# Attention pass re-pipelined across PE, ACT and DVE: group loop order, score and one-hot buffers, and removal of the second row transpose

A Trainium2 kernel in raw Bass, reviewed for correctness before it was run.

## The reference

~~~python
import numpy as np
import jax
import jax.numpy as jnp
def _softmax(x, axis=-1):
    return jax.nn.softmax(x, axis=axis)
def _gelu(x):
    return jax.nn.gelu(x, approximate=True)
def _silu(x):
    return jax.nn.silu(x)
def _sigmoid(x):
    return jax.nn.sigmoid(x)
def _layernorm(x, axis=-1, eps=1e-05):
    m = jnp.mean(x, axis=axis, keepdims=True)
    v = jnp.var(x, axis=axis, keepdims=True)
    return (x - m) / jnp.sqrt(v + eps)
def _scatter_add(tgt, idx, src, axis=0):
    return tgt.at[idx].add(src)
def _segment_sum(src, seg, n):
    return jax.ops.segment_sum(src, seg, n)
kernel_name = 'mk_gnn_resnorm_d4_gnn_r8_5e50b2'
def setup_inputs(seed: int=0):
    np.random.seed(seed)
    _w = jnp.asarray
    def _rec_inputs():
        import jax
        import jax.numpy as jnp
        _gk = jax.random.key(seed)
        x = -0.0005121 + 1.001 * jax.random.normal(jax.random.fold_in(_gk, 1), (12500, 64), jnp.float32)
        src = jax.random.randint(jax.random.fold_in(_gk, 2), (200000,), 0, 12500, jnp.int32)
        dst = jax.random.randint(jax.random.fold_in(_gk, 3), (200000,), 0, 12500, jnp.int32)
        _o = jnp.argsort(dst, stable=True)
        src = src[_o]
        dst = dst[_o]
        edge_attr_16 = -0.00010739 + 0.99994 * jax.random.normal(jax.random.fold_in(_gk, 12), (200000, 16), jnp.float32)
        edge_type_32 = jax.random.randint(jax.random.fold_in(_gk, 14), (200000,), 0, 32, jnp.int32)
        edge_weight = jax.random.uniform(jax.random.fold_in(_gk, 15), (200000,), jnp.float32, 0.0, 0.999998)
        return (x, src, dst, edge_attr_16, edge_type_32, edge_weight)
    x, src, dst, edge_attr_16, edge_type_32, edge_weight = _rec_inputs()
    def _L0_gnn_setup():
        import jax, jax.numpy as jnp
        import numpy as np
        N, D, E, DE, DG, H, DOUT = (6250, 64, 100000, 16, 64, 256, 64)
        def mish(x):
            return x * jnp.tanh(jax.nn.softplus(x))
        key = jax.random.key(seed)
        ks = jax.random.split(key, 8)
        return {'nodes': jax.random.normal(ks[0], (N, D), dtype=jnp.float32), 'edges': jax.random.normal(ks[1], (E, DE), dtype=jnp.float32), 'globals_': jax.random.normal(ks[2], (1, DG), dtype=jnp.float32), 'senders': jax.random.randint(ks[3], (E,), 0, N, dtype=jnp.int32), 'receivers': jax.random.randint(ks[4], (E,), 0, N, dtype=jnp.int32), 'We_kernel': jax.random.normal(ks[5], (DE, D), dtype=jnp.float32) * (1.0 / np.sqrt(DE)), 'We_bias': jnp.zeros((D,), dtype=jnp.float32), 'epsilon': jnp.zeros((1, 1), dtype=jnp.float32), 'W1': jax.random.normal(ks[6], (D + DG, H), dtype=jnp.float32) * (1.0 / np.sqrt(D + DG)), 'b1': jnp.zeros((H,), dtype=jnp.float32), 'W2': jax.random.normal(ks[7], (H, DOUT), dtype=jnp.float32) * (1.0 / np.sqrt(H)), 'b2': jnp.zeros((DOUT,), dtype=jnp.float32)}
    _L0_gnn_all = _L0_gnn_setup()
    _L0_gnn_in = {k: v for k, v in _L0_gnn_all.items() if k in ('globals_', 'We_kernel', 'We_bias', 'epsilon', 'W1', 'b1', 'W2', 'b2')}
    del _L0_gnn_all
    def _L1_gnn_setup():
        import jax, jax.numpy as jnp
        import numpy as np
        K_HOPS = 2
        key = jax.random.key(seed)
        k1, k2, k3, k4 = jax.random.split(key, 4)
        N, E, D_IN, D_OUT = (6250, 100000, 64, 64)
        x = jax.random.normal(k1, (N, D_IN), dtype=jnp.float32)
        edge_index = jax.random.randint(k2, (2, E), 0, N, dtype=jnp.int64)
        edge_weights = jax.random.uniform(k3, (E,), dtype=jnp.float32)
        weight = jax.random.normal(k4, (D_OUT, D_IN), dtype=jnp.float32) * (1.0 / np.sqrt(D_IN))
        bias = jnp.zeros((D_OUT,), dtype=jnp.float32)
        return {'x': x, 'edge_index': edge_index, 'edge_weights': edge_weights, 'weight': weight, 'bias': bias}
    _L1_gnn_all = _L1_gnn_setup()
    _L1_gnn_in = {k: v for k, v in _L1_gnn_all.items() if k in ('weight', 'bias')}
    del _L1_gnn_all
    def _L2_gnn_setup():
        import jax, jax.numpy as jnp
        import numpy as np
        N_NODES = 6250
        N_EDGES = 100000
        D = 64
        EPS = 1e-05
        key = jax.random.key(seed)
        k1, k2, k3 = jax.random.split(key, 3)
        z = jax.random.normal(k1, (N_NODES, D), dtype=jnp.float32)
        src = jax.random.randint(k2, (N_EDGES,), 0, N_NODES)
        dst = jax.random.randint(k3, (N_EDGES,), 0, N_NODES)
        gamma = jnp.ones((D,), dtype=jnp.float32)
        beta = jnp.zeros((D,), dtype=jnp.float32)
        return {'z': z, 'src': src, 'dst': dst, 'gamma': gamma, 'beta': beta}
    _L2_gnn_all = _L2_gnn_setup()
    _L2_gnn_in = {k: v for k, v in _L2_gnn_all.items() if k in ('gamma', 'beta')}
    del _L2_gnn_all
    def _L3_gnn_setup():
        import jax, jax.numpy as jnp
        import numpy as np
        N_NODES = 12500
        N_EDGES = 125000
        IN_F = 64
        OUT_F = 64
        N_REL = 32
        N_BASES = 30
        key = jax.random.key(seed)
        k = jax.random.split(key, 8)
        node_features = jax.random.normal(k[0], (N_NODES, IN_F), dtype=jnp.float32)
        senders = jax.random.randint(k[1], (N_EDGES,), 0, N_NODES, dtype=jnp.int32)
        receivers = jax.random.randint(k[2], (N_EDGES,), 0, N_NODES, dtype=jnp.int32)
        relation_types = jax.random.randint(k[3], (N_EDGES,), 0, N_REL, dtype=jnp.int32)
        basis = jax.random.normal(k[4], (N_BASES, IN_F, OUT_F), dtype=jnp.float32) * 0.01
        coeff = jax.random.normal(k[5], (N_REL, N_BASES), dtype=jnp.float32) * 0.01
        self_weight = jax.random.normal(k[6], (IN_F, OUT_F), dtype=jnp.float32) * 0.01
        bias = jnp.zeros((OUT_F,), dtype=jnp.float32)
        return {'node_features': node_features, 'senders': senders, 'receivers': receivers, 'relation_types': relation_types, 'basis': basis, 'coeff': coeff, 'self_weight': self_weight, 'bias': bias}
    _L3_gnn_all = _L3_gnn_setup()
    _L3_gnn_in = {k: v for k, v in _L3_gnn_all.items() if k in ('basis', 'coeff', 'self_weight', 'bias')}
    del _L3_gnn_all
    return {'x': x, 'src': src, 'dst': dst, 'edge_attr_16': edge_attr_16, 'edge_type_32': edge_type_32, 'edge_weight': edge_weight, 'L0_gnn_globals_': _L0_gnn_in['globals_'], 'L0_gnn_We_kernel': _L0_gnn_in['We_kernel'], 'L0_gnn_We_bias': _L0_gnn_in['We_bias'], 'L0_gnn_epsilon': _L0_gnn_in['epsilon'], 'L0_gnn_W1': _L0_gnn_in['W1'], 'L0_gnn_b1': _L0_gnn_in['b1'], 'L0_gnn_W2': _L0_gnn_in['W2'], 'L0_gnn_b2': _L0_gnn_in['b2'], 'L1_gnn_weight': _L1_gnn_in['weight'], 'L1_gnn_bias': _L1_gnn_in['bias'], 'L2_gnn_gamma': _L2_gnn_in['gamma'], 'L2_gnn_beta': _L2_gnn_in['beta'], 'L3_gnn_basis': _L3_gnn_in['basis'], 'L3_gnn_coeff': _L3_gnn_in['coeff'], 'L3_gnn_self_weight': _L3_gnn_in['self_weight'], 'L3_gnn_bias': _L3_gnn_in['bias']}
def reference(x, src, dst, edge_attr_16, edge_type_32, edge_weight, L0_gnn_globals_, L0_gnn_We_kernel, L0_gnn_We_bias, L0_gnn_epsilon, L0_gnn_W1, L0_gnn_b1, L0_gnn_W2, L0_gnn_b2, L1_gnn_weight, L1_gnn_bias, L2_gnn_gamma, L2_gnn_beta, L3_gnn_basis, L3_gnn_coeff, L3_gnn_self_weight, L3_gnn_bias):
    import jax
    import jax.numpy as jnp
    def _L0_gnn_ref(nodes, edges, globals_, senders, receivers, We_kernel, We_bias, epsilon, W1, b1, W2, b2):
        import jax, jax.numpy as jnp
        import numpy as np
        N, D, E, DE, DG, H, DOUT = (6250, 64, 100000, 16, 64, 256, 64)
        def mish(x):
            return x * jnp.tanh(jax.nn.softplus(x))
        num_nodes = nodes.shape[-2]
        sent = jnp.take(nodes, senders, axis=0)
        edge_feat = mish(sent + edges @ We_kernel + We_bias)
        aggr = jax.ops.segment_sum(edge_feat, receivers, num_segments=num_nodes)
        nodes = (1.0 + epsilon) * nodes + aggr
        glob = jnp.repeat(globals_, num_nodes, axis=-2)
        nodes = jnp.concatenate([nodes, glob], axis=-1)
        hidden = mish(nodes @ W1 + b1)
        out = hidden @ W2 + b2
        return out
    def _L1_gnn_ref(x, edge_index, edge_weights, weight, bias):
        import jax, jax.numpy as jnp
        import numpy as np
        K_HOPS = 2
        N = x.shape[0]
        self_loops = jnp.arange(N, dtype=edge_index.dtype)
        src = jnp.concatenate([edge_index[0], self_loops])
        dst = jnp.concatenate([edge_index[1], self_loops])
        ones = jnp.ones(src.shape[0], dtype=x.dtype)
        deg = jax.ops.segment_sum(ones, dst, num_segments=N)
        deg_inv_sqrt = jnp.where(deg > 0, jax.lax.rsqrt(deg), 0.0)
        norm = deg_inv_sqrt[src] * deg_inv_sqrt[dst]
        h = x
        for _ in range(K_HOPS):
            msg = h[src] * norm[:, None]
            h = jax.ops.segment_sum(msg, dst, num_segments=N)
        return h @ weight.T + bias
    def _L2_gnn_ref(z, src, dst, gamma, beta):
        import jax, jax.numpy as jnp
        import numpy as np
        N_NODES = 6250
        N_EDGES = 100000
        D = 64
        EPS = 1e-05
        n = z.shape[0]
        z_src = z[src]
        z_dst = z[dst]
        e = jax.nn.relu(jnp.sum(z_src * z_dst, axis=-1))
        e_max = jax.ops.segment_max(e, dst, num_segments=n)
        e_exp = jnp.exp(e - e_max[dst])
        denom = jax.ops.segment_sum(e_exp, dst, num_segments=n)
        alpha = e_exp / denom[dst]
        h = jax.ops.segment_sum(alpha[:, None] * z_src, dst, num_segments=n)
        mean = jnp.mean(h, axis=0)
        var = jnp.var(h, axis=0)
        h = (h - mean) * jax.lax.rsqrt(var + EPS) * gamma + beta
        return jax.nn.relu(h)
    def _L3_gnn_ref(node_features, senders, receivers, relation_types, basis, coeff, self_weight, bias):
        import jax, jax.numpy as jnp
        import numpy as np
        N_NODES = 12500
        N_EDGES = 125000
        IN_F = 64
        OUT_F = 64
        N_REL = 32
        N_BASES = 30
        num_nodes = node_features.shape[0]
        n_edges = senders.shape[0]
        rel_weights = jnp.einsum('rb,bio->rio', coeff, basis)
        src_features = node_features[senders]
        seg_ids = receivers * N_REL + relation_types
        agg = jax.ops.segment_sum(src_features, seg_ids, num_segments=num_nodes * N_REL)
        agg = agg.reshape(num_nodes, N_REL, node_features.shape[1])
        aggregated = jnp.einsum('nri,rio->no', agg, rel_weights)
        ones = jnp.ones((n_edges,), dtype=node_features.dtype)
        in_degree = jax.ops.segment_sum(ones, receivers, num_segments=num_nodes)
        in_degree = jnp.maximum(in_degree, 1.0)
        out = aggregated / in_degree[:, None]
        out = out + node_features @ self_weight
        out = out + bias
        return out
    edge_index = jnp.stack([src, dst])
    x = _layernorm(x + _L0_gnn_ref(x, edge_attr_16, L0_gnn_globals_, src, dst, L0_gnn_We_kernel, L0_gnn_We_bias, L0_gnn_epsilon, L0_gnn_W1, L0_gnn_b1, L0_gnn_W2, L0_gnn_b2), axis=-1)
    x = _layernorm(x + _L1_gnn_ref(x, edge_index, edge_weight, L1_gnn_weight, L1_gnn_bias), axis=-1)
    x = _layernorm(x + _L2_gnn_ref(x, src, dst, L2_gnn_gamma, L2_gnn_beta), axis=-1)
    x = _layernorm(x + _L3_gnn_ref(x, src, dst, edge_type_32, L3_gnn_basis, L3_gnn_coeff, L3_gnn_self_weight, L3_gnn_bias), axis=-1)
    return x
_drawn_inputs = setup_inputs
def setup_inputs(seed=0):
    import zlib
    import numpy as np
    out = dict(_drawn_inputs(seed))
    spreads = {'L0_gnn_We_bias': (0.0, 0.1),
     'L0_gnn_b1': (0.0, 0.304),
     'L0_gnn_b2': (0.0, 0.288),
     'L1_gnn_bias': (0.0, 0.1),
     'L2_gnn_gamma': (1.0, 0.2),
     'L2_gnn_beta': (0.0, 0.1),
     'L3_gnn_bias': (0.0, 0.1)}
    factors = {'L3_gnn_basis': 8.0, 'L3_gnn_coeff': 8.0}
    for name, (base, spread) in spreads.items():
        noise = np.random.default_rng([zlib.crc32(name.encode()), seed]).standard_normal(out[name].shape)
        drawn = base * np.exp(spread * noise) if base else spread * noise
        out[name] = jnp.asarray(drawn.astype(out[name].dtype))
    for name, factor in factors.items():
        out[name] = (out[name] * factor).astype(out[name].dtype)
    return out
~~~

## The kernel before

This version passed the check below.

Parts that the change does not touch are left out, as marked.

~~~python
from contextlib import ExitStack
import concourse.bass as bass
from concourse import mybir
F32 = mybir.dt.float32
I32 = mybir.dt.int32
ALU = mybir.AluOpType
ACT = mybir.ActivationFunctionType
AX = mybir.AxisListType.X
P = 128
N, E, D = 12500, 200000, 64
DE = 16
H = 256
NREL, NBASE = 32, 30
EPS = 1e-5
TINY = 1e-30
MISH_CAP = 10.0
C = 8
GE = P * C
NG = -(-E // GE)
TAIL = E - (NG - 1) * GE
TAILP = TAIL // C
R = 4
NI = NG // R
HG = NG // 2
W = 128
M1 = D + 1
CB = 7
NB = -(-N // P)
NCH = NB // CB
CW = CB * P
CD = CB * D
NP = NB * P
NACC = NP + W
LASTN = N - (NB - 1) * P
NPAD = NP - N
HALF = CW // 2
YW = NREL * D
assert NI * R == NG and HG * 2 == NG and NB == NCH * CB and TAILP * C == TAIL and R % 2 == 0
MESSAGES, HOP1, HOP2, ATTENTION, RELATIONS = range(5)
class Steps:
    def __init__(self, eng, sem):
        self.eng, self.sem, self.done, self.at, self.index, self.per = eng, sem, 0, 0, 0, 0
    def turn(self, index, per):
        self.index, self.per, self.at = index, per, 0
    def link(self, ins):
        ins.then_inc(self.sem, 1)
        self.at += 1
        self.eng.wait_ge(self.sem, self.index * self.per + (self.done + self.at))
    def end(self, turns):
        assert self.at == self.per, (self.at, self.per)
        self.done += turns * self.per
        self.index, self.per, self.at = 0, 0, 0
def gnn(nc, a, out, stop=9):
    with ExitStack() as ctx:
        def sb(name, shape, dt=F32):
            return ctx.enter_context(nc.sbuf_tensor(name, shape, dt))
        def sem(name):
            return ctx.enter_context(nc.semaphore(name))
        def psum(name, cols):
            return ctx.enter_context(nc.psum_tensor(name, [P, cols], F32))
        def scratch(name, shape, dt=F32):
            return nc.dram_tensor(name, shape, dt, kind="Internal").ap()
# ... lines 63 to 118 left out
        msg_v, msg_u = [third(tmp_flat, j) for j in range(2)], [third(hid_flat, j) for j in range(2)]
        msg_n, msg_r = third(tmp_flat, 2), third(hid_flat, 2)
        def blocks(t):
            return t.rearrange("p (b d) -> p b d", d=D)
        S2, T2, H2 = psum("S2", 1024), psum("T2", 1024), psum("H2", 1024)
        A1, O1 = psum("A1", 512), psum("O1", 512)
        names = """pool_const iota_ready small_loaded edges_loaded x_loaded pads_ready dve_steps
            weights_zero matrices_ready setup_pe setup_dve index_stored rel_index_ready group_ready group_stored
            group_loaded relw_ready relw_stored relw_loaded
            gather_started onehot_ready window_summed acc_added extra_ready extra_summed
            score_extra_ready score_extra_summed attrs_turned attrs_copied attrs_mixed exp_in exp_out msg_ready
            rows_turned rows_copied scored scores_read
            again_turned again_copied inverse_in inverse_out log_done root_log
            init_staged init_turned init_copied zeros_ready zero_copied x_final out_stored
            act_started pe_started dve_started root_in root_out product_ready low_copied high_copied y_free bn_sum_ready bn_summed""".split()
        s = {n: sem(n) for n in names}
        idx_ready = [sem(f"idx_ready{k}") for k in range(R)]
        gathered = [sem(f"gathered{k}") for k in range(R)]
        attr_loaded = [sem(f"attr_loaded{k}") for k in range(R)]
        y_stored = [sem(f"y_stored{k}") for k in range(2)]
        st = {p: {n: sem(f"stage{p}_{n}") for n in ["acc_copied", "hidden", "capped", "exp", "mish", "counts", "product", "staged",
                                                    "stage_free", "turned", "taken", "stored"]} for p in range(5)}
        block = ctx.enter_context(nc.Block())
        def table_chunk(p, it):
            return table[p].rearrange("(i b p) d -> i p b d", b=CB, p=P)[bass.ds(it, 1)].rearrange(
# ... lines 144 to 146 left out
        def acc_chunk(m, it):
            return acc[0:m, bass.ds(it * CW, CW)]
        def acc_total(p):
            return (p + 1) * NG + R
        src_v = src_index.rearrange("(g p c) -> g p c", p=P, c=C)
# ... lines 152 to 154 left out
        ROOTS = {MESSAGES: 0, HOP2: NCH, "bn": 2 * NCH, ATTENTION: 2 * NCH + 1, RELATIONS: 3 * NCH + 1}
        SMALL_LOADS = 3 * C + 2 + 2 + 1 + 4 + 3
        def group_values(eng, g, words):
            most = (N, NP // W, NG * NP // W, NG * NP // W)
            return [eng.value_load(grow[0:1, bass.ds(g * 4 + j, 1)], min_val=0, max_val=most[j]) for j in words]
# ... lines 160 to 162 left out
        def _(sp):
# ... lines 164 to 192 left out
            def edge_pass(p, view):
                attributes = p == MESSAGES
                for k in range(R):
                    if p:
                        sp.wait_ge(gathered[k], p * NI * C * 16)
                    if p == RELATIONS and k == 0:
                        sp.wait_ge(s["index_stored"], 32)
# ... lines 200 to 202 left out
                with sp.Fori(0, NI - 2) as it:
                    for k in range(R):
                        sp.wait_ge(gathered[k], it * (C * 16) + (p * NI + 1) * (C * 16))
                        sp.dma_start(idx[:, k, :], one(view, it * R + (R + k))).then_inc(idx_ready[k], 16)
                        if attributes:
                            sp.wait_ge(s["attrs_turned"], it * R + (k + 1))
                            sp.dma_start(attrs[:, k, :], one(attr_v, it * R + (R + k))).then_inc(attr_loaded[k], 16)
                for k in range(R):
                    g = NG - R + k
                    sp.wait_ge(gathered[k], (p * NI + NI - 1) * (C * 16))
                    sp.dma_start(idx[:, k, :], view[g]).then_inc(idx_ready[k], 16)
                    if attributes:
# ... lines 215 to 236 left out
            if stop >= 3:
                sp.sem_inc(s["y_free"], 2)
                y_rows = table[RELATIONS].rearrange("(n p r) d -> n p (r d)", p=P, r=NREL)
                with sp.Fori(0, NCH) as it:
                    for b in range(CB):
# ... lines 242 to 244 left out
                        for c in ([b - 1] if 0 < b < CB - 1 else [b - 1, b] if b else []):
                            before = sum(x % 2 == c % 2 for x in range(CB))
                            sp.wait_ge(y_stored[c % 2], it * (16 * before) + 16 * (c // 2 + 1))
                            sp.sem_inc(s["y_free"], 1)
                edge_pass(RELATIONS, rel_v)
# ... lines 250 to 257 left out
        def _(pool):
            pool.iota(prod[:, 0, :].bitcast(I32), pattern=[[1, W]], base=0, channel_multiplier=0).then_inc(
                s["iota_ready"], 1)
            pool.memset(ident[:, :], 0.0).then_inc(s["pool_const"], 1)
            pool.memset(valid[:, :], 1.0).then_inc(s["pool_const"], 1)
            pool.memset(prod[:, 1, :], 1.0).then_inc(s["pool_const"], 1)
# ... lines 264 to 270 left out
            def edge_pass(p, tab):
                with pool.Fori(0, NI) as it:
                    for k in range(R):
                        pool.wait_ge(s["acc_added"], it * R + (p * NG + k + 1))
                        pool.wait_ge(idx_ready[k], it * 16 + (p * NI + 1) * 16)
                        pool.sem_inc(s["gather_started"], 1)
                        for c in range(C):
# ... lines 278 to 289 left out
        def _(act):
# ... lines 291 to 314 left out
            with act.Fori(0, NCH) as it:
                act.activation(stage[:, :], xn[:, bass.ds(it * CB, CB), :].rearrange("p b d -> p (b d)"),
                               ACT.Copy).then_inc(s["init_staged"], 1)
                act.wait_ge(s["init_turned"], it + 1)
                act.sem_inc(s["act_started"], 1)
                act.activation(acc_chunk(D, it), H2[0:D, 0:CW], ACT.Identity, bias=0.0,
                               scale=cols[0:D, 3:4]).then_inc(s["init_copied"], 1)
            def root(out_, in_, value):
                act.wait_ge(s["root_in"], value)
                act.activation(out_, in_, ACT.Ln).then_inc(s["root_log"], 1)
                act.wait_ge(s["root_log"], value)
                act.activation(out_, out_, ACT.Exp, scale=-0.5).then_inc(s["root_out"], 1)
            def reciprocal(out_, in_, value):
                act.activation(out_, in_, ACT.Ln, bias=cols[:, 6:7]).then_inc(s["log_done"], 1)
                act.wait_ge(s["log_done"], value)
                act.activation(out_, out_, ACT.Exp, scale=-1.0).then_inc(s["inverse_out"], 1)
            def ring_loop(ahead, now):
                ahead(0, 0)
                with act.Fori(0, NI - 1) as it:
                    for k in range(R):
                        ahead(it * R + (k + 1), k + 1)
                        now(it * R + k)
                for k in range(R):
                    if k < R - 1:
                        ahead(NG - R + k + 1, k + 1)
                    now(NG - R + k)
            def copy_attrs(g, k):
                act.wait_ge(s["attrs_turned"], g + 1)
                act.activation(attrT[:, k % 2, :], T2[:, 512 * (k % 2):512 * (k % 2) + P], ACT.Copy).then_inc(
                    s["attrs_copied"], 1)
            def exp_messages(g, k):
                act.wait_ge(s["exp_in"], g + 1)
                act.activation(msg_u[k % 2], msg_u[k % 2], ACT.Exp).then_inc(s["exp_out"], 1)
            def invert(g):
                act.wait_ge(s["inverse_in"], g + 1)
                reciprocal(msg_r, msg_n, g + 1)
            def message_step(g, k, more=True):
                if more:
                    copy_attrs(g + 2, k + 2)
                invert(g + 1)
                if more:
                    exp_messages(g + 2, k + 2)
            copy_attrs(0, 0)
# ... lines 358 to 364 left out
            for k in range(R - 1):
                message_step(NG - R + k, k, k < R - 2)
            act.wait_ge(s["acc_added"], acc_total(MESSAGES))
            q = st[MESSAGES]
            with act.Fori(0, NCH) as it:
                act.activation(chunkT[0:M1, :], acc_chunk(M1, it), ACT.Copy).then_inc(q["acc_copied"], 1)
                for m in range(2):
                    act.wait_ge(q["capped"], it * 2 + (m + 1))
                    act.activation(hid[:, m, :], hid[:, m, :], ACT.Exp).then_inc(q["exp"], 1)
                for m in range(2):
                    act.wait_ge(s["inverse_in"], it * 2 + (NG + m + 1))
                    reciprocal(tmp[:, 1, :], tmp[:, 0, :], it * 2 + (NG + m + 1))
                root(small[:, 5:7, :], small[:, 2:4, :], it + (ROOTS[MESSAGES] + 1))
                act.wait_ge(q["turned"], it + 1)
                act.sem_inc(s["act_started"], 1)
                act.activation(acc_chunk(D, it), H2[0:D, 0:CW], ACT.Copy).then_inc(q["taken"], 1)
            if stop >= 1:
                act.wait_ge(s["acc_added"], acc_total(HOP1))
                q = st[HOP1]
                with act.Fori(0, NCH) as it:
                    act.activation(chunkT[0:D, :], acc_chunk(D, it), ACT.Copy).then_inc(q["acc_copied"], 1)
                    act.wait_ge(q["turned"], it + 1)
                    act.sem_inc(s["act_started"], 1)
                    act.activation(acc_chunk(D, it), H2[0:D, 0:CW], ACT.Copy).then_inc(q["taken"], 1)
                act.wait_ge(s["acc_added"], acc_total(HOP2))
                act.wait_ge(s["zeros_ready"], 2)
                q = st[HOP2]
                with act.Fori(0, NCH) as it:
                    act.activation(chunkT[0:D, :], acc_chunk(D, it), ACT.Copy).then_inc(q["acc_copied"], 1)
                    act.wait_ge(q["acc_copied"], it + 1)
                    act.sem_inc(s["act_started"], 1)
                    act.activation(acc_chunk(M1, it), hid[0:M1, 1, :], ACT.Copy).then_inc(s["zero_copied"], 1)
                    root(small[:, 5, :], small[:, 2, :], it + (ROOTS[HOP2] + 1))
                    act.wait_ge(q["turned"], it + 1)
                    act.sem_inc(s["act_started"], 1)
                    act.activation(zT[0:D, bass.ds(it * CW, CW)], H2[0:D, 0:CW], ACT.Copy).then_inc(q["taken"], 1)
            if stop >= 2:
                def copy_rows(g, k):
                    for h in range(2):
                        act.wait_ge(s["rows_turned"], g * 2 + (h + 1))
                        act.activation(rowsT[:, 512 * h:512 * (h + 1)], T2[0:D, 512 * h:512 * (h + 1)],
                                       ACT.Copy).then_inc(s["rows_copied"], 1)
                def exp_scores(g):
                    nx, = group_values(act, g, [1])
                    with act.If(nx > 0):
                        before, = group_values(act, g, [2])
                        with act.Fori(0, nx) as i:
                            act.wait_ge(s["again_turned"], before + i + 1)
                            act.sem_inc(s["act_started"], 1)
                            act.activation(rowsT[:, :], T2[0:D, :], ACT.Copy).then_inc(s["again_copied"], 1)
                    act.wait_ge(s["exp_in"], g + (NG + 1))
                    act.activation(score8[:, 1, :], score8[:, 0, :], ACT.Exp).then_inc(s["exp_out"], 1)
                ring_loop(copy_rows, exp_scores)
                act.wait_ge(s["acc_added"], acc_total(ATTENTION))
                q = st[ATTENTION]
                with act.Fori(0, NCH) as it:
                    act.activation(chunkT[0:M1, :], acc_chunk(M1, it), ACT.Copy).then_inc(q["acc_copied"], 1)
                    act.wait_ge(q["acc_copied"], it + 1)
                    act.sem_inc(s["act_started"], 1)
                    act.activation(acc_chunk(D, it), hid[0:D, 1, :], ACT.Copy).then_inc(s["zero_copied"], 1)
                    act.wait_ge(q["product"], it + 1)
            if stop >= 3:
                q = st[RELATIONS]
                act.sem_inc(s["high_copied"], 1)
                root(bn[:, 5, :], bn[:, 0, :], ROOTS["bn"] + 1)
                with act.Fori(0, NCH) as it:
                    root(small[:, 5, :], small[:, 2, :], it + (ROOTS[ATTENTION] + 1))
                    act.wait_ge(st[ATTENTION]["turned"], it + 1)
                    act.activation(chunkT[0:D, :], H2[0:D, 0:CW], ACT.Copy).then_inc(st[ATTENTION]["taken"], 1)
                    for b in range(CB):
                        act.wait_ge(s["product_ready"], it * (2 * CB) + (2 * b + 2))
                        act.wait_ge(s["y_free"], it * CB + (max(b, 1) + 1))
                        act.activation(ybuf[b % 2][:, 1024:2048], T2[:, :], ACT.Copy).then_inc(s["high_copied"], 1)
                act.wait_ge(s["acc_added"], acc_total(RELATIONS))
                with act.Fori(0, NCH) as it:
                    act.activation(chunkT[0:D, :], acc_chunk(D, it), ACT.Copy).then_inc(q["acc_copied"], 1)
                    act.wait_ge(q["product"], it + 1)
                    root(small[:, 5, :], small[:, 2, :], it + (ROOTS[RELATIONS] + 1))
        @block.tensor
        def _(pe):
# ... lines 445 to 477 left out
            pe.wait_ge(s["x_loaded"], 48)
            pe.wait_ge(s["setup_dve"], 6)
            for k in range(D * D // 512):
                if k:
                    pe.wait_ge(s["relw_ready"], k)
                pe.matmul(A1[0:NREL, :], coeffT[:, :], basis[:, 512 * k:512 * (k + 1)], start=True,
                          stop=True).then_inc(s["setup_pe"], 1)
            with pe.Fori(0, NCH) as it:
                pe.wait_ge(s["init_staged"], it + 1)
                turn_chunk().then_inc(s["init_turned"], 1)
                pe.wait_ge(s["init_copied"], it + 1)
            pe.wait_ge(s["group_loaded"], 16)
            def ring_loop(ahead, now, by):
                for k in range(by):
                    ahead(k, k, 0)
                with pe.Fori(0, NI - 1) as it:
                    for k in range(R):
                        ahead(it * R + (k + by), (k + by) % R, it + (k + by) // R)
                        now(it * R + k, k, it)
                for k in range(R):
                    if k < R - by:
                        ahead(NG - R + k + by, k + by, NI - 1)
                    now(NG - R + k, k, NI - 1)
            def window_sum(p, lhs, width, wait_input):
                def now(g, k, it):
                    nx, = group_values(pe, g, [1])
                    wait_input(g, k, it)
                    pe.wait_ge(s["onehot_ready"], g + (p * (NG + 1) + 1))
                    pe.wait_ge(s["acc_added"], g + (p * NG + R - 1))
                    o = [A1, O1][k % 2][0:width, 0:W]
                    for c in range(C):
                        last = pe.matmul(o, lhs(k, c), onehot[:, k % 2, c, :], start=(c == 0), stop=(c == C - 1))
                    last.then_inc(s["window_summed"], 1)
                    with pe.If(nx > 0):
                        before, total = group_values(pe, g, [2, 3])
                        with pe.Fori(0, nx) as i:
                            pe.wait_ge(s["extra_ready"], before + total * p + i + 1)
                            for c in range(C):
                                last = pe.matmul(H2[0:width, 512:512 + W], lhs(k, c), prod[:, c, :], start=(c == 0),
                                                 stop=(c == C - 1))
                            last.then_inc(s["extra_summed"], 1)
                return now
            def mix_attrs(g, k, it):
                at = slice(512 * (k % 2), 512 * (k % 2) + 512)
                pe.wait_ge(attr_loaded[k], it * 16 + 16)
                pe.transpose(T2[:, at.start:at.start + P], attrs[:, k, :], ident[:, :]).then_inc(
                    s["attrs_turned"], 1)
                pe.matmul(S2[:, at], ones[0:1, :], rowb[0:1, 0, :], start=True, stop=False)
                pe.wait_ge(s["attrs_copied"], g + 1)
                pe.matmul(S2[:, at], attrT[:, k % 2, :], attrw[:, :], start=False, stop=True).then_inc(
                    s["attrs_mixed"], 1)
            ring_loop(mix_attrs, window_sum(MESSAGES, lambda k, c: msg[:, c, :], M1,
                                            lambda g, k, it: pe.wait_ge(s["msg_ready"], g + 1)), 2)
            q = st[MESSAGES]
            with pe.Fori(0, NCH) as it:
                pe.wait_ge(q["acc_copied"], it + 1)
                for m in range(2):
                    for j in range(2):
                        last = pe.matmul([S2, T2][m][:, 512 * j:512 * j + HALF], w1[:, 0, P * m:P * (m + 1)],
                                         chunkT[0:D, HALF * j:HALF * (j + 1)], start=True, stop=True)
                    last.then_inc(q["hidden"], 1)
                turn_back(M1).then_inc(q["counts"], 1)
                pe.matmul(O1[:, 0:CD], ones[0:1, :], rowb[0:1, 1, 0:CD], start=True, stop=False,
                          skip_group_check=True)
                pe.wait_ge(q["mish"], it + 1)
# ... lines 543 to 550 left out
            def hop(p):
                now = window_sum(p, lambda k, c: rows[:, k, c, 0:D], D,
                                 lambda g, k, it: pe.wait_ge(gathered[k], it * (C * 16) + (p * NI + 1) * (C * 16)))
                with pe.Fori(0, NI) as it:
                    for k in range(R):
# ... lines 556 to 561 left out
                        pe.wait_ge(q["acc_copied"], it + 1)
                        if p == HOP1:
                            turn_back(D).then_inc(q["product"], 1)
                        else:
                            for b in range(CB):
                                last = pe.matmul(A1[:, D * b:D * (b + 1)], chunkT[0:D, P * b:P * (b + 1)],
                                                 w3[:, 1, :], start=True, stop=True)
                            last.then_inc(q["product"], 1)
                        pe.wait_ge(q["staged"], it + 1)
                        turn_chunk().then_inc(q["turned"], 1)
                        pe.wait_ge(q["taken"], it + 1)
            if stop >= 2:
                def score(g, k, it):
                    w, = group_values(pe, g, [0])
                    pe.wait_ge(gathered[k], it * (C * 16) + (ATTENTION * NI + 1) * (C * 16))
                    pe.sem_inc(s["pe_started"], 1)
                    for c in range(C):
                        ins = pe.transpose(T2[0:D, P * c:P * (c + 1)], rows[:, k, c, 0:D], ident[:, :])
                        if c % 4 == 3:
                            ins.then_inc(s["rows_turned"], 1)
                    pe.wait_ge(s["scores_read"], g + 1)
                    for c in range(C):
                        if c % 4 == 0:
                            pe.wait_ge(s["rows_copied"], g * 2 + (c // 4 + 1))
                            pe.sem_inc(s["pe_started"], 1)
                        last = pe.matmul(S2[:, P * c:P * (c + 1)], rowsT[:, P * c:P * (c + 1)],
                                         zT[0:D, bass.ds(w, W)], start=True, stop=True)
                    last.then_inc(s["scored"], 1)
                def score_further(g, k, it):
                    nx, = group_values(pe, g, [1])
                    with pe.If(nx > 0):
                        w, before = group_values(pe, g, [0, 2])
                        with pe.Fori(0, nx) as i:
                            for c in range(C):
                                ins = pe.transpose(T2[0:D, P * c:P * (c + 1)], rows[:, k, c, 0:D], ident[:, :])
                            ins.then_inc(s["again_turned"], 1)
                            pe.wait_ge(s["again_copied"], before + i + 1)
                            pe.wait_ge(s["score_extra_ready"], before + i + 1)
                            pe.sem_inc(s["pe_started"], 1)
                            for c in range(C):
                                last = pe.matmul(H2[:, P * c:P * (c + 1)], rowsT[:, P * c:P * (c + 1)],
                                                 zT[0:D, further(pe, w, i)], start=True, stop=True)
                            last.then_inc(s["score_extra_summed"], 1)
                    pe.wait_ge(s["msg_ready"], g + (NG + 1))
                ring_loop(score, window_sum(ATTENTION, lambda k, c: msg[:, c, :], M1, score_further), 1)
                q = st[ATTENTION]
                with pe.Fori(0, NCH) as it:
                    pe.wait_ge(q["acc_copied"], it + 1)
                    turn_back(M1).then_inc(q["product"], 1)
                    pe.wait_ge(q["counts"], it + 1)
            if stop >= 3:
                for k in range(2):
                    pe.wait_ge(s["bn_sum_ready"], k + 1)
                    pe.matmul(O1[:, 0:CD], ones[:, :], hid[:, 0, 0:CD], start=True, stop=True).then_inc(
                        s["bn_summed"], 1)
                with pe.Fori(0, NCH) as it:
                    pe.wait_ge(q["staged"], it + 1)
# ... lines 619 to 641 left out
        def _(dve):
# ... lines 643 to 701 left out
            steps.done, steps.at = steps.at, 0
            def build_onehot(g, half):
                at = dstrel[:, bass.ds(g, 1), :].rearrange("p a c -> p (a c)")
                tt(onehot[:, half, :, :], iota[:, :].unsqueeze(1).to_broadcast([P, C, W]),
                   at.unsqueeze(2).to_broadcast([P, C, W]), ALU.is_equal).then_inc(s["onehot_ready"], 1)
            def further_onehot(ready):
# ... lines 708 to 710 left out
                return tt(prod[:, :, :], iota[:, :].unsqueeze(1).to_broadcast([P, C, W]),
                          dx[:, :].unsqueeze(2).to_broadcast([P, C, W]), ALU.is_equal)
            def add_windows(p, g, k, width, w, nx):
                with dve.If(nx > 0):
                    before, total = group_values(dve, g, [2, 3])
                    dve.tensor_copy(dx[:, :], dstrel[:, bass.ds(g, 1), :].rearrange("p a c -> p (a c)"))
                    with dve.Fori(0, nx) as i:
                        further_onehot(None).then_inc(s["extra_ready"], 1)
                        dve.drain()
                        dve.wait_ge(s["extra_summed"], before + total * p + i + 1)
                        at = acc[0:width, further(dve, w, i)]
                        tt(at, at, H2[0:width, 512:512 + W], ALU.add)
                    dve.drain()
                dve.wait_ge(s["window_summed"], g + (p * NG + 1))
                dve.wait_ge(s["acc_added"], g + (p * NG + R))
                at = acc[0:width, bass.ds(w, W)]
                tt(at, at, [A1, O1][k % 2][0:width, 0:W], ALU.add).then_inc(s["acc_added"], 1)
            def pass_loop(p, per, body):
                build_onehot(0, 0)
                with dve.Fori(0, NI) as it:
# ... lines 731 to 734 left out
                steps.end(NI)
                dve.wait_ge(s["acc_added"], acc_total(p))
            def newton(n, r, a):
                link(stt(a, n, 2.0, r, ALU.add, ALU.mult))
                link(stt(a, a, -2.0, r, ALU.add, ALU.mult))
                return stt(a, n, -1.0, a, ALU.mult, ALU.mult)
            def message_inputs(g, k, it):
# ... lines 742 to 744 left out
                link(tt(blocks(v), blocks(S2[:, 512 * (k % 2):512 * (k % 2 + 1)]), rows[:, k, :, 0:D], ALU.add))
                ts(u, v, MISH_CAP, None, ALU.min).then_inc(s["exp_in"], 1)
            def numerator(g, k):
                u = msg_u[k % 2]
                dve.wait_ge(s["exp_out"], g + 1)
                stt(msg_n, u, 2.0, u, ALU.add, ALU.mult).then_inc(s["inverse_in"], 1)
            def mish_factor(g, k):
                dve.wait_ge(s["inverse_out"], g + 1)
                link(newton(msg_n, msg_r, msg_u[k % 2]))
            def message(k):
                tt(msg[:, :, 0:D], blocks(msg_u[k % 2]), blocks(msg_v[k % 2]), ALU.mult).then_inc(s["msg_ready"], 1)
            def message_step(g, k, it, more=True):
                w, nx = group_values(dve, g, [0, 1])
                numerator(g + 1, k + 1)
                if more:
                    dve.wait_ge(s["msg_ready"], g + 1)
                    message_inputs(g + 2, (k + 2) % R, it + (k + 2) // R)
                mish_factor(g + 1, k + 1)
# ... lines 763 to 785 left out
            add_windows(MESSAGES, NG - 1, R - 1, M1, w, nx)
            dve.wait_ge(s["acc_added"], acc_total(MESSAGES))
            def root_newton(r, v, a):
                link(tt(a, v, r, ALU.mult))
# ... lines 790 to 806 left out
            with dve.Fori(0, NCH) as it:
                steps.turn(it, 7 + 3 + 1 + 7 + 3 + 2)
                halves = "p (q n) -> p q n"
                for m in range(2):
                    dve.wait_ge(q["hidden"], it * 2 + (m + 1))
                    ts(hid[:, m, :].rearrange(halves, q=2), [S2, T2][m][:, :].rearrange(halves, q=2)[:, :, 0:HALF],
                       cols[:, 4 + m:5 + m], MISH_CAP, ALU.add, ALU.min).then_inc(q["capped"], 1)
                for m in range(2):
                    dve.wait_ge(q["exp"], it * 2 + (m + 1))
                    u, n, r = hid[:, m, :], tmp[:, 0, :], tmp[:, 1, :]
                    stt(n, u, 2.0, u, ALU.add, ALU.mult).then_inc(s["inverse_in"], 1)
                    dve.wait_ge(s["inverse_out"], it * 2 + (NG + m + 1))
                    link(newton(n, r, u))
                    ins = stt(u.rearrange(halves, q=2), [S2, T2][m][:, :].rearrange(halves, q=2)[:, :, 0:HALF],
# ... lines 821 to 823 left out
                    else:
                        ins.then_inc(q["mish"], 1)
                dve.wait_ge(q["counts"], it + 1)
                count = A1[:, 0:M1 * CB].rearrange("p (b m) -> p b m", m=M1)[:, :, D]
# ... lines 828 to 841 left out
            if stop >= 1:
                def hop_sum(p):
                    def body(g, k, it, w, nx):
                        build_onehot(g + 1, (k + 1) % 2)
                        add_windows(p, g, k, D, w, nx)
# ... lines 847 to 862 left out
                with dve.Fori(0, NCH) as it:
                    steps.turn(it, 3 + 7)
                    dve.wait_ge(q["product"], it + 1)
                    link(tt(y, blocks(A1[:, 0:CD]), by_node(nodes(dinv, it)), ALU.mult))
                    link(tt(y, y, nodes(xn, it), ALU.add))
                    link(tt(y, y, by_feature(bvec[:, 0, :]), ALU.add))
                    rstd = layernorm(y, it, ROOTS[p_now])
                    tt(nodes(xn, it), centred, by_node(rstd), ALU.mult)
                    dve.wait_ge(q["stage_free"], it + 1)
                    tt(out_stage, centred, by_node(rstd), ALU.mult).then_inc(q["staged"], 1)
                    dve.wait_ge(q["taken"], it + 1)
                steps.end(NCH)
            if stop >= 2:
                dve.sem_inc(s["scores_read"], 1)
                def attention(g, k, it, w, nx):
                    dve.wait_ge(s["scored"], g + 1)
                    dve.wait_ge(s["onehot_ready"], g + (ATTENTION * (NG + 1) + 1))
                    tt(prod[:, :, :], onehot[:, k % 2, :, :], S2[:, :].rearrange("p (c n) -> p c n", n=W),
                       ALU.mult).then_inc(s["scores_read"], 1)
                    dve.wait_ge(s["scores_read"], g + 2)
                    link(dve.tensor_reduce(score8[:, 0, :], prod[:, :, :], AX, ALU.add))
                    dve.sem_inc(s["dve_started"], 1)
                    with dve.If(nx > 0):
                        before, = group_values(dve, g, [2])
                        dve.tensor_copy(dx[:, :], dstrel[:, bass.ds(g, 1), :].rearrange("p a c -> p (a c)"))
                        with dve.Fori(0, nx) as i:
                            further_onehot(None).then_inc(s["score_extra_ready"], 1)
                            dve.drain()
                            dve.wait_ge(s["score_extra_summed"], before + i + 1)
                            tt(prod[:, :, :], prod[:, :, :], H2[:, :].rearrange("p (c n) -> p c n", n=W), ALU.mult)
                            dve.drain()
                            dve.tensor_reduce(score8[:, 2, :], prod[:, :, :], AX, ALU.add)
                            dve.drain()
                            tt(score8[:, 0, :], score8[:, 0, :], score8[:, 2, :], ALU.add)
                        dve.drain()
                    dve.sem_inc(s["exp_in"], 1)
                    dve.wait_ge(s["exp_out"], g + (NG + 1))
                    link(ts(score8[:, 3, :], score8[:, 1, :], 1.0, None, ALU.max))
                    tt(msg[:, :, :], rows[:, k, :, :], score8[:, 3, :].unsqueeze(2).to_broadcast([P, C, M1]),
                       ALU.mult).then_inc(s["msg_ready"], 1)
                    build_onehot(g + 1, (k + 1) % 2)
                    add_windows(ATTENTION, g, k, M1, w, nx)
                pass_loop(ATTENTION, 2, attention)
                q = st[ATTENTION]
                hsum = hid[:, 0, 0:CD]
                steps.turn(0, 0)
                link(dve.memset(hsum, 0.0))
                steps.done, steps.at = steps.done + steps.at, 0
                with dve.Fori(0, NCH) as it:
                    steps.turn(it, 4)
                    dve.wait_ge(q["product"], it + 1)
                    sums = A1[:, 0:M1 * CB].rearrange("p (b m) -> p b m", m=M1)
                    link(ts(small[:, 0, :], sums[:, :, D], TINY, None, ALU.max))
                    link(dve.reciprocal(small[:, 1, :], small[:, 0, :]))
                    link(tt(small[:, 2, :], small[:, 1, :], nodes(valid, it), ALU.mult))
                    ins = tt(nodes(hn, it), sums[:, :, 0:D], by_node(small[:, 2, :]), ALU.mult)
                    ins.then_inc(q["counts"], 1)
                    dve.wait_ge(q["counts"], it + 1)
                    link(tt(blocks(hsum), blocks(hsum), nodes(hn, it), ALU.add))
                steps.end(NCH)
            if stop >= 3:
                total, mean, scale, shift, sq = (bn[:, j, :] for j in range(5))
# ... lines 925 to 980 left out
_INS = ['x', 'src', 'dst', 'edge_attr_16', 'edge_type_32', 'L0_gnn_globals_', 'L0_gnn_We_kernel', 'L0_gnn_We_bias',
        'L0_gnn_epsilon', 'L0_gnn_W1', 'L0_gnn_b1', 'L0_gnn_W2', 'L0_gnn_b2', 'L1_gnn_weight', 'L1_gnn_bias',
        'L2_gnn_gamma', 'L2_gnn_beta', 'L3_gnn_basis', 'L3_gnn_coeff', 'L3_gnn_self_weight', 'L3_gnn_bias']
STOP = 9
def kernel(**inputs):
# ... lines 986 to 990 left out
    for name in _INS:
        arrays[f"in_{name}"] = np.ascontiguousarray(inputs[name])
        handles[name] = nc.dram_tensor(f"in_{name}", arrays[f"in_{name}"].shape,
                                       mybir.dt.from_np(arrays[f"in_{name}"].dtype), kind="ExternalInput").ap()
    out = nc.dram_tensor("out", (N, D), F32, kind="ExternalOutput").ap()
# ... lines 996 to 998 left out
~~~

## The change

The attention pass is reordered so that each engine has work for a later group while the current group is summed. PE turns the rows of group g+2 and scores them around the window sum of group g. DVE scores group g+1 before it adds group g's window, then builds one-hot g+2 and weighs g+1. Further-window scores now run before the next group's rows replace `rowsT`, so the second transpose and copy, with their two semaphores, are dropped.

~~~diff
--- before.py
+++ after.py
@@ -127,9 +127,9 @@
             group_loaded relw_ready relw_stored relw_loaded
             gather_started onehot_ready window_summed acc_added extra_ready extra_summed
             score_extra_ready score_extra_summed attrs_turned attrs_copied attrs_mixed exp_in exp_out msg_ready
             rows_turned rows_copied scored scores_read
-            again_turned again_copied inverse_in inverse_out log_done root_log
+            inverse_in inverse_out log_done root_log
             init_staged init_turned init_copied zeros_ready zero_copied x_final out_stored
             act_started pe_started dve_started root_in root_out product_ready low_copied high_copied y_free bn_sum_ready bn_summed""".split()
         s = {n: sem(n) for n in names}
         idx_ready = [sem(f"idx_ready{k}") for k in range(R)]
@@ -327,18 +327,8 @@
             def reciprocal(out_, in_, value):
                 act.activation(out_, in_, ACT.Ln, bias=cols[:, 6:7]).then_inc(s["log_done"], 1)
                 act.wait_ge(s["log_done"], value)
                 act.activation(out_, out_, ACT.Exp, scale=-1.0).then_inc(s["inverse_out"], 1)
-            def ring_loop(ahead, now):
-                ahead(0, 0)
-                with act.Fori(0, NI - 1) as it:
-                    for k in range(R):
-                        ahead(it * R + (k + 1), k + 1)
-                        now(it * R + k)
-                for k in range(R):
-                    if k < R - 1:
-                        ahead(NG - R + k + 1, k + 1)
-                    now(NG - R + k)
             def copy_attrs(g, k):
                 act.wait_ge(s["attrs_turned"], g + 1)
                 act.activation(attrT[:, k % 2, :], T2[:, 512 * (k % 2):512 * (k % 2) + P], ACT.Copy).then_inc(
                     s["attrs_copied"], 1)
@@ -398,24 +388,27 @@
                     act.wait_ge(q["turned"], it + 1)
                     act.sem_inc(s["act_started"], 1)
                     act.activation(zT[0:D, bass.ds(it * CW, CW)], H2[0:D, 0:CW], ACT.Copy).then_inc(q["taken"], 1)
             if stop >= 2:
-                def copy_rows(g, k):
+                def copy_rows(g):
                     for h in range(2):
                         act.wait_ge(s["rows_turned"], g * 2 + (h + 1))
                         act.activation(rowsT[:, 512 * h:512 * (h + 1)], T2[0:D, 512 * h:512 * (h + 1)],
                                        ACT.Copy).then_inc(s["rows_copied"], 1)
                 def exp_scores(g):
-                    nx, = group_values(act, g, [1])
-                    with act.If(nx > 0):
-                        before, = group_values(act, g, [2])
-                        with act.Fori(0, nx) as i:
-                            act.wait_ge(s["again_turned"], before + i + 1)
-                            act.sem_inc(s["act_started"], 1)
-                            act.activation(rowsT[:, :], T2[0:D, :], ACT.Copy).then_inc(s["again_copied"], 1)
                     act.wait_ge(s["exp_in"], g + (NG + 1))
                     act.activation(score8[:, 1, :], score8[:, 0, :], ACT.Exp).then_inc(s["exp_out"], 1)
-                ring_loop(copy_rows, exp_scores)
+                copy_rows(0)
+                copy_rows(1)
+                exp_scores(0)
+                with act.Fori(0, NI - 1) as it:
+                    for k in range(R):
+                        copy_rows(it * R + (k + 2))
+                        exp_scores(it * R + (k + 1))
+                for k in range(R - 1):
+                    if k < R - 2:
+                        copy_rows(NG - R + k + 2)
+                    exp_scores(NG - R + k + 1)
                 act.wait_ge(s["acc_added"], acc_total(ATTENTION))
                 q = st[ATTENTION]
                 with act.Fori(0, NCH) as it:
                     act.activation(chunkT[0:M1, :], acc_chunk(M1, it), ACT.Copy).then_inc(q["acc_copied"], 1)
@@ -486,19 +479,14 @@
                 pe.wait_ge(s["init_staged"], it + 1)
                 turn_chunk().then_inc(s["init_turned"], 1)
                 pe.wait_ge(s["init_copied"], it + 1)
             pe.wait_ge(s["group_loaded"], 16)
-            def ring_loop(ahead, now, by):
-                for k in range(by):
-                    ahead(k, k, 0)
+            def ring_loop(step):
                 with pe.Fori(0, NI - 1) as it:
                     for k in range(R):
-                        ahead(it * R + (k + by), (k + by) % R, it + (k + by) // R)
-                        now(it * R + k, k, it)
+                        step(it * R + k, k, it, 2)
                 for k in range(R):
-                    if k < R - by:
-                        ahead(NG - R + k + by, k + by, NI - 1)
-                    now(NG - R + k, k, NI - 1)
+                    step(NG - R + k, k, NI - 1, min(2, R - 1 - k))
             def window_sum(p, lhs, width, wait_input):
                 def now(g, k, it):
                     nx, = group_values(pe, g, [1])
                     wait_input(g, k, it)
@@ -525,10 +513,17 @@
                 pe.matmul(S2[:, at], ones[0:1, :], rowb[0:1, 0, :], start=True, stop=False)
                 pe.wait_ge(s["attrs_copied"], g + 1)
                 pe.matmul(S2[:, at], attrT[:, k % 2, :], attrw[:, :], start=False, stop=True).then_inc(
                     s["attrs_mixed"], 1)
-            ring_loop(mix_attrs, window_sum(MESSAGES, lambda k, c: msg[:, c, :], M1,
-                                            lambda g, k, it: pe.wait_ge(s["msg_ready"], g + 1)), 2)
+            sum_messages = window_sum(MESSAGES, lambda k, c: msg[:, c, :], M1,
+                                      lambda g, k, it: pe.wait_ge(s["msg_ready"], g + 1))
+            def message_step(g, k, it, more):
+                if more == 2:
+                    mix_attrs(g + 2, (k + 2) % R, it + (k + 2) // R)
+                sum_messages(g, k, it)
+            mix_attrs(0, 0, 0)
+            mix_attrs(1, 1, 0)
+            ring_loop(message_step)
             q = st[MESSAGES]
             with pe.Fori(0, NCH) as it:
                 pe.wait_ge(q["acc_copied"], it + 1)
                 for m in range(2):
@@ -570,41 +565,53 @@
                         pe.wait_ge(q["staged"], it + 1)
                         turn_chunk().then_inc(q["turned"], 1)
                         pe.wait_ge(q["taken"], it + 1)
             if stop >= 2:
-                def score(g, k, it):
-                    w, = group_values(pe, g, [0])
+                def turn_rows(g, k, it):
                     pe.wait_ge(gathered[k], it * (C * 16) + (ATTENTION * NI + 1) * (C * 16))
                     pe.sem_inc(s["pe_started"], 1)
                     for c in range(C):
                         ins = pe.transpose(T2[0:D, P * c:P * (c + 1)], rows[:, k, c, 0:D], ident[:, :])
                         if c % 4 == 3:
                             ins.then_inc(s["rows_turned"], 1)
+                def score(g, w):
                     pe.wait_ge(s["scores_read"], g + 1)
                     for c in range(C):
                         if c % 4 == 0:
                             pe.wait_ge(s["rows_copied"], g * 2 + (c // 4 + 1))
                             pe.sem_inc(s["pe_started"], 1)
                         last = pe.matmul(S2[:, P * c:P * (c + 1)], rowsT[:, P * c:P * (c + 1)],
                                          zT[0:D, bass.ds(w, W)], start=True, stop=True)
                     last.then_inc(s["scored"], 1)
-                def score_further(g, k, it):
-                    nx, = group_values(pe, g, [1])
+                def score_further(g):
+                    w, nx = group_values(pe, g, [0, 1])
                     with pe.If(nx > 0):
-                        w, before = group_values(pe, g, [0, 2])
+                        before, = group_values(pe, g, [2])
                         with pe.Fori(0, nx) as i:
-                            for c in range(C):
-                                ins = pe.transpose(T2[0:D, P * c:P * (c + 1)], rows[:, k, c, 0:D], ident[:, :])
-                            ins.then_inc(s["again_turned"], 1)
-                            pe.wait_ge(s["again_copied"], before + i + 1)
                             pe.wait_ge(s["score_extra_ready"], before + i + 1)
                             pe.sem_inc(s["pe_started"], 1)
                             for c in range(C):
                                 last = pe.matmul(H2[:, P * c:P * (c + 1)], rowsT[:, P * c:P * (c + 1)],
                                                  zT[0:D, further(pe, w, i)], start=True, stop=True)
                             last.then_inc(s["score_extra_summed"], 1)
-                    pe.wait_ge(s["msg_ready"], g + (NG + 1))
-                ring_loop(score, window_sum(ATTENTION, lambda k, c: msg[:, c, :], M1, score_further), 1)
+                sum_weighted = window_sum(ATTENTION, lambda k, c: msg[:, c, :], M1,
+                                          lambda g, k, it: pe.wait_ge(s["msg_ready"], g + (NG + 1)))
+                def attention_step(g, k, it, more):
+                    if more:
+                        score_further(g + 1)
+                    if more == 2:
+                        w, = group_values(pe, g + 2, [0])
+                        turn_rows(g + 2, (k + 2) % R, it + (k + 2) // R)
+                    sum_weighted(g, k, it)
+                    if more == 2:
+                        score(g + 2, w)
+                for k in range(2):
+                    w, = group_values(pe, k, [0])
+                    turn_rows(k, k, 0)
+                    score(k, w)
+                    if k == 0:
+                        score_further(0)
+                ring_loop(attention_step)
                 q = st[ATTENTION]
                 with pe.Fori(0, NCH) as it:
                     pe.wait_ge(q["acc_copied"], it + 1)
                     turn_back(M1).then_inc(q["product"], 1)
@@ -873,9 +880,10 @@
                     dve.wait_ge(q["taken"], it + 1)
                 steps.end(NCH)
             if stop >= 2:
                 dve.sem_inc(s["scores_read"], 1)
-                def attention(g, k, it, w, nx):
+                def scores(g, k):
+                    nx, = group_values(dve, g, [1])
                     dve.wait_ge(s["scored"], g + 1)
                     dve.wait_ge(s["onehot_ready"], g + (ATTENTION * (NG + 1) + 1))
                     tt(prod[:, :, :], onehot[:, k % 2, :, :], S2[:, :].rearrange("p (c n) -> p c n", n=W),
                        ALU.mult).then_inc(s["scores_read"], 1)
@@ -895,15 +903,37 @@
                             dve.drain()
                             tt(score8[:, 0, :], score8[:, 0, :], score8[:, 2, :], ALU.add)
                         dve.drain()
                     dve.sem_inc(s["exp_in"], 1)
+                def weigh(g, k):
                     dve.wait_ge(s["exp_out"], g + (NG + 1))
                     link(ts(score8[:, 3, :], score8[:, 1, :], 1.0, None, ALU.max))
                     tt(msg[:, :, :], rows[:, k, :, :], score8[:, 3, :].unsqueeze(2).to_broadcast([P, C, M1]),
                        ALU.mult).then_inc(s["msg_ready"], 1)
-                    build_onehot(g + 1, (k + 1) % 2)
+                def attention_step(g, k):
+                    w, nx = group_values(dve, g, [0, 1])
+                    scores(g + 1, k + 1)
                     add_windows(ATTENTION, g, k, M1, w, nx)
-                pass_loop(ATTENTION, 2, attention)
+                    build_onehot(g + 2, k % 2)
+                    weigh(g + 1, (k + 1) % R)
+                build_onehot(0, 0)
+                build_onehot(1, 1)
+                steps.turn(0, 2)
+                scores(0, 0)
+                weigh(0, 0)
+                steps.end(1)
+                with dve.Fori(0, NI - 1) as it:
+                    steps.turn(it, 2 * R)
+                    for k in range(R):
+                        attention_step(it * R + k, k)
+                steps.end(NI - 1)
+                steps.turn(0, 2 * (R - 1))
+                for k in range(R - 1):
+                    attention_step(NG - R + k, k)
+                steps.end(1)
+                w, nx = group_values(dve, NG - 1, [0, 1])
+                add_windows(ATTENTION, NG - 1, R - 1, M1, w, nx)
+                dve.wait_ge(s["acc_added"], acc_total(ATTENTION))
                 q = st[ATTENTION]
                 hsum = hid[:, 0, 0:CD]
                 steps.turn(0, 0)
                 link(dve.memset(hsum, 0.0))
~~~

## The check

The check is the build for the chip, then a run in the instruction-level simulator with its race detector on. The run must end, and the outputs must be finite and agree with the reference within bounds. The ways it can end:

A. it passes
B. a data race: two accesses to the same memory (SBUF, PSUM or DRAM) that nothing orders, a PSUM bank conflict among them
C. a semaphore race: a wait that different increments can meet, or an increment or clear that is not ordered with a wait and can change what the wait sees
D. deadlock or hang: instructions wait on each other for ever, whether the build finds the cycle, the simulator stops, or the run times out
E. NaN or inf turns up in an output or on the way
F. wrong values: finite, but they differ from the reference by more than the check allows
G. a read of memory that was never written or still holds another tile's data, or an access out of bounds
H. the build refuses the kernel: no space, an operand or instruction that the hardware rules do not allow, or a check of the builder such as low-precision accumulation
I. the chip stops the program with an error

## The review, before the run

NG = 196, NI = 49, R = 4. Steady step g:
- PE: `score_further(g+1)`, `turn_rows(g+2)`, sum g, `score(g+2)`.
- DVE: `scores(g+1)`, add g, one-hot g+2, weigh g+1.
- ACT: copy g+2, exp g+1. This is the old ACT order without the repeated copies.

**rowsT.** This carries the most risk, since the second transpose is gone.
- `copy_rows(g+2)` overwrites group g+1 after `rows_turned`. Those transposes are issued on PE after `score(g+1)` and `score_further(g+1)`.
- TensorE completes in program order, and the old version relied on the same order. Safe.

**T2.** `turn_rows(g+2)` follows `score(g+1)`, which waited for `rows_copied` up to 2(g+1)+2, so both halves have been read. Each half is its own bank.

**S2.** `score(g+2)` waits `scores_read` >= g+3. The seed of 1 plus reads 0 to g+1 gives g+3 exactly. In the prologue, `score(1)` waits for 2, which `scores(0)` supplies.

**onehot.** It has two halves.
- `build_onehot(g + 2, k % 2)` replaces group g's half after `add_windows` has waited `window_summed`. `scores(g)` read that half long before.
- Count: 2 in the prologue plus 195 steps = 197 = NG+1, so the base `p * (NG + 1)` still holds for RELATIONS.
- The largest index into `dstrel` is NG, as before.
- The early `build_onehot(1, 1)` follows the HOP2 wait on `acc_total`, so PE has finished with that half.

**msg and score8.**
- `weigh(g+1)` writes `msg` after `window_summed` for g and any `extra_summed`. PE's sum waits `msg_ready`.
- `scores(g+2)` rewrites `score8` row 0 after `weigh(g+1)` waited `exp_out`.
- ACT rewrites row 1 only after the next `exp_in`, which comes after the linked `max` read it.

**rows.** Pool refills a slot after the add of g-4. Both readers, `turn_rows` and `weigh`, precede that group's sum and therefore its add. PE's gather wait uses `it + (k + 2) // R` and slot `(k + 2) % R`, which is correct across the wrap.

**H2, prod, dx on the further-window path.**
- DVE finishes `scores(g+1)`, with drains, before `add_windows(g)` raises `extra_ready`. PE cannot overwrite H2 under the read.
- PE's next `score_further` waits `score_extra_ready`, which is raised after the drain in `add_windows`.
- `dx` is reloaded for each use. Apart from the in-place multiply by H2, which follows a drain, `prod` is rewritten only after `extra_summed` or a completed reduce.

**A1/O1.** Sum g waits for the add of g-2, and parity follows k because R is even.

**Counts.**
- ACT copies: 0, 1, then 2..193, then 194 and 195. Exps: 0, 1..192, 193..195.
- PE's tail `more` is 2, 2, 1, 0. The last turn and score are 195, and the last further call is 195.
- DVE `scores` and `weigh` cover 0..195, and add 195 stands alone at the end.
- Links: 2 + 48·8 + 6 = 392 = 2·NG. Each `steps.end` assertion holds: 2, 8 and 6.

**Deadlock.**
- ACT's `copy_rows(1)` comes before `exp_scores(0)`. It needs only `turn_rows(1)`, which needs `score(0)` and perhaps DVE's further windows. None of these needs an exp.
- In the steady state `weigh(g+1)` needs exp g+1, behind copy g+2, behind `turn_rows(g+2)`, which PE issues before sum g. Of the adds, its gather needs none later than that of g-2.
- `score_further(g+1)` meets DVE in `scores(g+1)`, which waits for nothing PE has yet to issue.
- At the end, sum 195 waits for `weigh(195)`, done in DVE's last step.

**Messages.** The new PE `ring_loop` gives the same order as before: two ahead, then ahead and sum, with the ahead call in the tail for k = 0 and 1.

**Build.** `again_turned` and `again_copied` lose all their visible uses. The old ACT `ring_loop` has no other visible caller. PE and DVE now hold `w` across an If, as `add_windows` already did. DVE holds slightly more live registers.

**Numerics.** The arithmetic and the order of adds are unchanged.

Least trusted: the reuse of `rowsT` across `score_further(g+1)` and `turn_rows(g+2)`. It rests on PE program order rather than a semaphore. After that come register lifetimes across the nested Ifs.

A 83%, B 6%, C 2%, D 4%, E 0.5%, F 1.5%, G 1%, H 1.5%, I 0.5%

Forecast: A.

## The result

The version passed the check.

## Why

In the steady step PE runs `score_further(g + 1)`, `turn_rows` for g+2, the sum of g, then `score(g + 2, w)`. DVE runs `scores(g + 1, k + 1)`, the add of g, the one-hot of g+2, then `weigh` of g+1. ACT keeps its old sequence of row copies and exponentials: copy 0, copy 1, exp 0, copy 2, exp 1 and so on.

**rowsT.** ACT overwrites it with g+2 after `act.wait_ge(s["rows_turned"], g * 2 + (h + 1))`. The transposes that raise this semaphore follow all of PE's matmuls on g+1's rows. The Trainium skill, "TensorE: Matmul & The Clock Gate", states that matmuls complete in program order, and a transpose is one. This is why the second transpose could go. With `score_further(g + 1)` placed after `turn_rows`, it could have multiplied the rows of g+2 wherever a further window exists.

**T2 and S2.** `turn_rows` of g+2 comes after `score(g+1)`, which has waited for both halves of `rows_copied`. `score(g+2)` waits `scores_read` >= g+3, and the seed of 1 plus the reads 0 to g+1 give exactly g+3.

**onehot and msg.** `build_onehot(g + 2, k % 2)` and `weigh` both come after `add_windows(ATTENTION, g, k, M1, w, nx)`. That call waits for `window_summed` and, where there are further windows, for `extra_summed`. Moving either before the add would let DVE write what PE's sum of g may still read. Builds are 2 + 195 = 197 = NG+1, so the wait bases of RELATIONS hold.

**Further windows.** DVE handles the further scores of g+1 before the further sums of g, and PE keeps the same order. Suppose PE ran the sum of g first, with further windows in both groups. PE would stand in the sum, waiting for `extra_ready`. DVE would raise it only in `add_windows` of g, but would still stand in the earlier `scores(g + 1, k + 1)`, waiting for `score_extra_summed`. PE would issue that only after the sum: a cycle.

**rows.** Pool refills a slot after the add of the group four earlier. Both readers of that group come before its add. Of the adds, the gather for g+2 therefore waits for none later than that of g-2.

**Counts.** Copies and exponentials each cover 0 to 195. DVE links are 2 + 48·8 + 6 = 392, with 2, 8 and 6 per turn matching `steps.turn`. PE's tail values of `more` are 2, 2, 1, 0.

**Not settled.** The pass does not show that the further-window path ran. Edges are sorted by `dst`, a full group is 1024 consecutive edges, and the mean degree is 16. A full group thus spans about 64 nodes against W = 128. If a window starts at the group's first node, `nx` is 0 for nearly every group. The lines that compute `grow` are left out. No run above isolates any single ordering; the slips described are not run.

## On a chip

The reuse of `rowsT` rests on matmuls completing in program order, which the TensorE page of the Trainium skill reports from chip traces, so that order should carry over. Nothing shown measures the speed of the new order, and nothing shown runs the further-window path on a chip. ScalarE's table-based `Exp` is approximate on silicon according to the Trainium skill's "ScalarE: Activation LUTs"; whether the simulator gives the same bits is not shown.

## The review in hindsight

The forecast was right. The deciding step was to ask what orders ACT's overwrite of `rowsT` after the second transpose was gone. The review found it in PE's issue order: "Those transposes are issued on PE after `score(g+1)` and `score_further(g+1)`." Exact counts backed the rest: g+3 for `scores_read`, 197 one-hot builds and 392 links.

One gap is real. The review worked through H2, `prod` and `dx` as if the further windows would be exercised, and did not ask how often `nx` exceeds 0. The reference answers most of that: sorted destinations and about 16 edges per node put a full group at about 64 nodes, half a window. A fault confined to that path might not have shown in this check, which bears on the forecast and on what a pass proves.

## What to carry to other kernels

When a pipeline is made one stage deeper, list every shared buffer and check that its last reader has completed, not merely been issued, before the signal that lets the next writer start. Program position alone does not show this where a sequencer-only increment carries the signal. Where two engines each handle two kinds of optional work over one channel, check that both take them in the same order. Count seeds, prologue, loop and tail together for each semaphore. Then work out from the inputs which branches the check is likely to run, since a pass says little about a branch with no trips.
